# A change to a kernel

A Trainium2 kernel in raw Bass. Each change is traced through the code before it is run; then its result is given, and at the end why.

## The inputs

From the reference program:

~~~python
kernel_name = 'mk_macaron_d2_jaxref_r8_692c98'
~~~

The reference program's inputs, by name, type and shape:

~~~text
L0_attn_x: float32 [4, 1024, 128]
L0_attn_Wi: float32 [128, 128]
L0_attn_bi: float32 [128]
L0_attn_Wh: float32 [128, 128]
L0_attn_bh: float32 [128]
L0_ffn_w_up: float32 [512, 128]
L0_ffn_w_down: float32 [128, 512]
L1_attn_guidance_trajectories: float32 [64, 128]
L1_ffn_attn_mask: bool [512, 512]
L1_ffn_Wg: float32 [128, 16]
L1_ffn_Wq: float32 [16, 128, 64]
L1_ffn_bq: float32 [16, 64]
L1_ffn_Wkv: float32 [16, 128, 128]
L1_ffn_bkv: float32 [16, 128]
L1_ffn_Wo: float32 [16, 64, 128]
L1_ffn_bo: float32 [128]
L1_ffn_ln_g: float32 [128]
L1_ffn_ln_b: float32 [128]
~~~

## The kernel

This version passes the check below. Parts that the changes do not touch are left out, as marked.

~~~python
import math
from contextlib import ExitStack
import concourse.bass as bass
from concourse import mybir
fp32 = mybir.dt.float32
fp16 = mybir.dt.float16
bf16 = mybir.dt.bfloat16
ALU = mybir.AluOpType
ACT = mybir.ActivationFunctionType
P = 128
BATCH = 4
TIME = 1024
D = 128
FF = 512
BLOCKS = FF // P
STEPS = P // BATCH
TILES = TIME * BATCH // P
GUIDES = 64
WINDOW = 8
LN_EPS = 1e-5
RMS_EPS = 1e-8
MAG_EPS = 1e-6
WSUM_EPS = 1e-8
GUIDE = 0.4
HALF_MAX = 65504.0
LO = 2048.0
def build(nc, x, wup_t, wdown_t, wi_t, wh_t, b_i, b_h, guides, ln_g, ln_b, ident32, ident16, diag_mask,
          window_mats, window_eps, out):
    ctx = ExitStack()
    with ctx:
        def sb(name, shape, dt=fp32):
            return ctx.enter_context(nc.sbuf_tensor(name, shape, dt))
        def bank(name, dt=fp32):
            return ctx.enter_context(nc.psum_tensor(name, [P, 512], dt))
        def sem(name):
            return ctx.enter_context(nc.semaphore(name))
        X = sb("X", [P, TILES * D])
        up_w = sb("up_w", [P, FF], fp16)
        down_w = sb("down_w", [P, BLOCKS * D], fp16)
# ... lines 40 to 46 left out
        id32 = sb("id32", [P, P])
        id16 = sb("id16", [P, P], fp16)
        dmask = sb("dmask", [P, 2 * P])
# ... lines 50 to 58 left out
        p_mhalf = sb("p_mhalf", [P, 1])
        w32 = sb("w32", [P, 2, FF])
        wtmp = sb("wtmp", [P, 2, FF])
        wsign = sb("wsign", [P, FF])
        absum = sb("absum", [P, 2])
        warm = sb("warm", [P, 1])
        thr = sb("thr", [P, 4])
        rw32 = sb("rw32", [P, 2, P])
        rtmp = sb("rtmp", [P, 2, P])
        rbias = sb("rbias", [P, 2, P])
        rbias1 = sb("rbias1", [1, 2, P])
# ... lines 70 to 77 left out
        guess = [sb(f"guess{i}", [P, P], fp16) for i in range(2)]
        h_lo = [sb(f"h_lo{i}", [P, P], fp16) for i in range(2)]
        h_near = [sb(f"h_near{i}", [P, P], fp16) for i in range(2)]
        xi16 = sb("xi16", [P, P], fp16)
        F = {}
# ... lines 83 to 124 left out
        Z = [bank("Z0"), bank("Z1")]
        HF = bank("HF")
        U = [bank("U0"), bank("U1")]
        ZP = bank("ZP")
        DN = bank("DN")
        TA = bank("TA")
        T, A, T_pre = TA[:, 0:P], TA[:, 2 * P:2 * P + D + 1], DN[:, 0:P]
        S = {}
# ... lines 133 to 136 left out
        for n in ("lnbn", "lnmv", "lnr", "xn", "xnT", "xnhi", "xnlo", "hT", "x2",
# ... lines 138 to 140 left out
                  "vn", "v", "vhi", "vlo", "win", "wden", "wrec", "wscale", "x5", "n2bn", "n2mv", "n2r", "eps",
                  "n2t", "n2xb", "x6",
                  "z", "h", "near", "zp", "guess", "hlo", "xi", "xi16", "stored",
                  "in_x0", "in_x1", "in_x", "in_up", "in_down", "in_id", "in_mask", "in_r", "in_b1", "in_b", "in_g", "in_i16", "in_c", "in_ln",
                  "split", "stepT", "stepTs", "exT", "abs", "sign", "abs_down", "vgate", "shifts", "ghi", "glo", "wcol", "thr_sum", "thr", "tern", "below", "gprep", "gps", "gpe", "ones",
                  "pconst", "bsplit", "biased", "ones16", "lnready", "pads"):
            S[n] = sem(n)
        z_ready, h_ready, hlo_ready = S["z"], S["h"], S["hlo"]
        near_ready, zp_ready, guess_ready = S["near"], S["zp"], S["guess"]
        block = ctx.enter_context(nc.Block())
        def after(eng, name, n):
            if isinstance(n, int) and n <= 0:
                return
            eng.wait_ge(S[name], n)
        def tile_of(t):
            return X[:, bass.ds(t * D, D)]
        def stages(r, only=None):
            if only:
                return tuple(only == s for s in ("pre", "first", "traj", "last"))
            if isinstance(r, int):
                return (r + 1 < TILES, 0 <= r - 1 < TILES, 0 <= r - 2 < TILES, 0 <= r - 3 < TILES)
            return True, True, True, True
# ... lines 163 to 180 left out
        def mixed(r):
            return DN[:, 0:P] if r == TILES else x2[1 - r % 2][:]
        def post_T(r):
            return ZP[:, 0:P] if isinstance(r, int) and r == TILES else T
        def down_bank(s, n):
            if s == "pre":
                return DN
            return Z[1] if isinstance(n, int) and n == TILES else U[0]
        def step_of(r):
            if isinstance(r, int) and r >= TILES:
                return (Z[0] if r == TILES else U[1])[:, 0:P]
            return diff[:]
        def is_last(r):
            return isinstance(r, int) and r == TILES + 1
        def scores(r, width, stage):
            if is_last(r):
                return (HF if stage == 1 else Z[1])[:, 0:width]
            return A[:, 0:width]
        def unit_bank(r):
            return DN[:, 0:P] if r == TILES + 1 else T
        def pre_count(r):
            return min(r + 2, TILES) if isinstance(r, int) else r + 2
        @block.sync
        def _(sp):
            def moves(r, par, k, only=None):
                _, _, traj, last = stages(r, only)
                n_b, n_c = r - 1, r - 2
                row, col = (r - 3) * P, (r - 3) * D
                if k == 6 and traj and r < TILES:
                    after(sp, "emb", n_b)
                    sp.dma_start(emb_before[BATCH:P, :], emb[par][0:P - BATCH, :]).then_inc(S["shift"], 16)
                    if r == 2:
                        sp.dma_start(emb_before[0:BATCH, :], emb[par][0:BATCH, :]).then_inc(S["shift"], 16)
                if k == 12 and traj and r < TILES - 1:
                    after(sp, "diff", n_b)
                    sp.dma_start(emb_before[0:BATCH, :], emb[par][P - BATCH:P, :]).then_inc(S["shift"], 16)
                if k == 10 and last:
                    after(sp, "x6", n_c)
                    sp.dma_start(out[bass.ds(row, P), :], X[:, bass.ds(col, D)]).then_inc(S["stored"], 16)
            sp.dma_start(X[:, 0:D], x[0:P, :]).then_inc(S["in_x0"], 16)
            sp.dma_start(w32[:, 0, :], wup_t).then_inc(S["in_up"], 16)
            sp.dma_start(w32[:, 1, :].rearrange("p (b d) -> p b d", b=BLOCKS),
                         wdown_t.rearrange("(b p) d -> p b d", p=P)).then_inc(S["in_down"], 16)
            sp.dma_start(id32[:], ident32).then_inc(S["in_id"], 16)
            sp.dma_start(rw32[:, 0, :], wi_t).then_inc(S["in_r"], 16)
            sp.dma_start(rw32[:, 1, :], wh_t).then_inc(S["in_r"], 16)
            sp.dma_start(rbias1[:, 0, :], b_i).then_inc(S["in_b1"], 16)
            sp.dma_start(rbias1[:, 1, :], b_h).then_inc(S["in_b1"], 16)
            sp.dma_start(dmask[:], diag_mask).then_inc(S["in_mask"], 16)
            for c in range(4):
                lo, hi = max(c * TILES // 4, 1), (c + 1) * TILES // 4
                sp.dma_start(X[:, lo * D:hi * D].rearrange("p (n d) -> p n d", d=D),
                             x[lo * P:hi * P, :].rearrange("(n p) d -> p n d", p=P)).then_inc(S["in_x" if c else "in_x1"], 16)
                if c == 0:
                    sp.dma_start(id16[:], ident16).then_inc(S["in_i16"], 16)
                    sp.dma_start(g32[:], guides).then_inc(S["in_g"], 16)
                    sp.dma_start(half_g[:], ln_g.partition_broadcast(P)).then_inc(S["in_ln"], 16)
                    sp.dma_start(half_b[:], ln_b.partition_broadcast(P)).then_inc(S["in_ln"], 16)
            sp.dma_start(rbias[:, 0, :], b_i[0].partition_broadcast(P)).then_inc(S["in_b"], 16)
            sp.dma_start(rbias[:, 1, :], b_h[0].partition_broadcast(P)).then_inc(S["in_b"], 16)
            sp.dma_start(weps[:], window_eps).then_inc(S["in_c"], 16)
            sp.dma_start(wmats[:], window_mats).then_inc(S["in_c"], 16)
            def iteration(r, par):
                for k in range(STEPS):
                    moves(r, par, k)
            for r in range(2, TILES):
                iteration(r, r % 2)
            for r, stage, k in after_recurrence():
                moves(r, r % 2, k, stage)
            sp.wait_ge(S["stored"], 16 * TILES)
        @block.gpsimd
        def _(pool):
            nc.gpsimd.memset(p_half[:], 0.5).then_inc(S["pconst"], 1)
            nc.gpsimd.memset(p_mhalf[:], -0.5).then_inc(S["pconst"], 1)
            nc.gpsimd.memset(ones16[:], 1.0).then_inc(S["ones16"], 1)
            nc.gpsimd.memset(guide_hat[:], 0.0).then_inc(S["pads"], 1)
            nc.gpsimd.memset(guide_val[:], 0.0).then_inc(S["pads"], 1)
            pool.wait_ge(S["pconst"], 2)
            def bias_parts():
                pool.wait_ge(S["in_b"], 32)
                nc.gpsimd.tensor_tensor(bsum[:], rbias[:, 0, :], rbias[:, 1, :], ALU.add).then_inc(S["bsplit"], 1)
                pool.wait_ge(S["bsplit"], 1)
                nc.gpsimd.tensor_copy(bpart[:, 0, :], bsum[:]).then_inc(S["bsplit"], 1)
                pool.wait_ge(S["bsplit"], 2)
                nc.gpsimd.tensor_tensor(brest[:], bsum[:], bpart[:, 0, :], ALU.subtract).then_inc(S["bsplit"], 1)
                pool.wait_ge(S["bsplit"], 3)
                nc.gpsimd.tensor_copy(bpart[:, 1, :], brest[:]).then_inc(S["bsplit"], 1)
                pool.wait_ge(S["bsplit"], 4)
                nc.gpsimd.tensor_tensor(bpart[:, 2, :], brest[:], bpart[:, 1, :], ALU.subtract).then_inc(S["bsplit"], 1)
                pool.wait_ge(S["in_id"], 16)
                pool.wait_ge(S["bsplit"], 5)
                for row in range(3):
                    nc.gpsimd.tensor_tensor(bpart[:, row, :], bpart[:, row, :],
                                            id32[:, row:row + 1].to_broadcast([P, P]),
                                            ALU.mult).then_inc(S["bsplit"], 1)
                pool.wait_ge(S["bsplit"], 7)
                nc.gpsimd.tensor_tensor(bias_rows[:], bpart[:, 0, :], bpart[:, 1, :], ALU.add).then_inc(S["bsplit"], 1)
                pool.wait_ge(S["bsplit"], 9)
                nc.gpsimd.tensor_tensor(bias_rows[:], bias_rows[:], bpart[:, 2, :], ALU.add).then_inc(S["biased"], 1)
            def g_low(s, n, half):
                f = F[s]
                after(pool, s + f"g{half}", n)
                b = slice(2 * half, 2 * half + 2)
                nc.gpsimd.tensor_tensor(
                    f["g_parts"][:, b, 1, :], f["g"][:, half * 256:half * 256 + 256].rearrange("p (b c) -> p b c", b=2),
                    f["g_parts"][:, b, 0, :], ALU.subtract).then_inc(S[s + f"glo{half}"], 1)
            def root(dst, src, exponent, need, made, n):
                after(pool, need, n)
                nc.gpsimd.tensor_tensor(dst, src, exponent, ALU.pow).then_inc(S[made], 1)
            def fill(r, par, k, only=None):
# ... lines 291 to 332 left out
                if k == 22 and r == 0:
                    bias_parts()
                if k == 0 and r == 0:
                    pool.wait_ge(S["in_id"], 16)
                    nc.gpsimd.tensor_scalar(minus_before[:, 0:BATCH], id32[:, P - BATCH:P], -1.0, None,
                                            ALU.mult).then_inc(S["shifts"], 1)
                    nc.gpsimd.memset(minus_before[:, BATCH:P], 0.0).then_inc(S["shifts"], 1)
                    nc.gpsimd.tensor_scalar(minus_four[:, 0:BATCH], id32[:, 0:BATCH], 1.0, None,
                                            ALU.mult).then_inc(S["shifts"], 1)
                    nc.gpsimd.tensor_tensor(minus_four[:, BATCH:P], id32[:, BATCH:P], id32[:, 0:P - BATCH],
                                            ALU.subtract).then_inc(S["shifts"], 1)
                q = 2 if r == TILES - 1 else 0
                if k == 25 - q and first:
# ... lines 346 to 353 left out
            def iteration(r, par):
                for k in range(STEPS):
                    fill(r, par, k)
# ... lines 357 to 361 left out
        def _(act):
            def step(r, par, k):
                cols = slice(BATCH * k, BATCH * k + BATCH)
                if not (r == 0 and k == 0):
                    act.wait_ge(z_ready, r * STEPS + k)
                nc.scalar.activation(HF[:, cols], Z[par][:, cols], ACT.Tanh).then_inc(h_ready, 1)
                nc.scalar.activation(h_near[par][:, cols], Z[par][:, cols], ACT.Tanh).then_inc(near_ready, 1)
            def foresee(r, par, k):
                cols = slice(BATCH * k, BATCH * k + BATCH)
                first = r == 0 and k == 0
                if first:
                    act.wait_ge(S["xi16"], 1)
                else:
                    act.wait_ge(zp_ready, r * STEPS + (k + 1))
                nc.scalar.activation(guess[par][:, cols], (Z[par] if first else ZP)[:, cols],
                                     ACT.Tanh).then_inc(guess_ready, 1)
            def high(dst, src, need, made, n, scale=1.0):
                after(act, need, n)
                nc.scalar.activation(dst, src, ACT.Copy, scale=scale).then_inc(S[made], 1)
            def gelu_high(s, n, half, told):
                after(act, s + f"up{half}", n)
                done = nc.scalar.activation(F[s]["g_parts"][:, 2 * half:2 * half + 2, 0, :],
                                            U[half][:, 0:256].rearrange("p (b c) -> p b c", b=2), ACT.Gelu)
                if told:
                    done.then_inc(S[s + "ghi"], 1)
            def gelu_full(s, n, half):
                nc.scalar.activation(F[s]["g"][:, half * 256:half * 256 + 256], U[half][:, 0:256],
                                     ACT.Gelu).then_inc(S[s + f"g{half}"], 1)
            def fill(r, par, k, only=None):
                pre, first, traj, last = stages(r, only)
                n_pre, n_a, n_b, n_c = r + 2, r, r - 1, r - 2
                if k == 0 and r == -1:
                    act.wait_ge(S["in_up"], 16)
                    nc.scalar.activation(wtmp[:, 0, :], w32[:, 0, :], ACT.Abs,
                                         accum_out=absum[:, 0:1]).then_inc(S["abs"], 1)
                    nc.scalar.activation(wsign[:], w32[:, 0, :], ACT.Sign).then_inc(S["sign"], 1)
                if k == 2 and r == -1:
                    act.wait_ge(S["in_down"], 16)
                    nc.scalar.activation(wtmp[:, 1, :], w32[:, 1, :], ACT.Abs,
                                         accum_out=absum[:, 1:2]).then_inc(S["abs_down"], 1)
                if k == 3 and pre:
                    high(F["pre"]["a_hi"][:], T_pre, "prexsT", "prea_hi", n_pre)
                if k == 7 and pre:
                    gelu_high("pre", n_pre, 0, r == -1)
                if k == 8 and first:
                    high(F["post"]["a_hi"][:], post_T(r), "postxsT", "posta_hi", n_a)
                if k == 9 and pre:
                    gelu_full("pre", n_pre, 0)
                if k == 10 and pre:
                    gelu_high("pre", n_pre, 1, r == -1)
                if k == 11 and pre:
                    gelu_full("pre", n_pre, 1)
                if k == 12 and traj:
                    after(act, "diff", n_b)
                    nc.scalar.activation(sq_junk[:], step_of(r), ACT.Square, accum_out=mag2[:]).then_inc(S["mag2"], 1)
                if k == 14 and traj and is_last(r):
                    high(step_T[:], Z[0][:, 0:P], "stepT", "stepTs", 1)
                if k == 13 and first:
                    gelu_high("post", n_a, 0, r == TILES)
                if k == 14 and first:
                    gelu_full("post", n_a, 0)
                if k == 15 and traj:
                    after(act, "mag", n_b)
                    nc.scalar.activation(mw[par][:], mag[:], ACT.Tanh, scale=2.0).then_inc(S["mw"], 1)
                if k == 16 and first:
                    gelu_high("post", n_a, 1, r == TILES)
                if k == 17 and traj and not is_last(r):
                    high(u_hi[:], unit_bank(r), "unitT", "uhi", n_b)
                if k == 28 and traj and is_last(r):
                    high(gate_hi[:], v[par][:, D:D + 1], "vgate", "ghi", n_b, 1.0 / LO)
                if k == 18 and first:
                    gelu_full("post", n_a, 1)
                if k == 20 and traj and is_last(r):
                    after(act, "dots", n_b)
                    after(act, "imag", n_b)
                    nc.scalar.activation(th[:, 0:GUIDES], HF[:, 0:GUIDES], ACT.Tanh, scale=imag[:]).then_inc(S["th"], 1)
                if k == 20 and traj and not is_last(r):
                    after(act, "dots", n_b)
                    nc.scalar.activation(th[:], scores(r, P, 1), ACT.Tanh).then_inc(S["th"], 1)
                if k == 25 and pre:
                    high(xn_hi[:], T, "xnT", "xnhi", n_pre)
                if k == 27 and traj and is_last(r):
                    high(ex_hi[0:GUIDES, :], ZP[0:GUIDES, 0:P], "exT", "exhi", 1)
                if k == 27 and traj and not is_last(r):
                    high(ex_hi[:], ex[:], "ex", "exhi", n_b)
                if k == 31 and traj and not is_last(r):
                    high(v_hi[par][:], v[par][:], "v", "vhi", n_b, 1.0 / LO)
            def turn(r, par, k):
                fill(r, par, k)
                n, side = (r, par) if k + 1 < STEPS else (r + 1, 1 - par)
                if 0 <= n < TILES:
                    foresee(n, side, (k + 1) % STEPS)
                    step(n, side, (k + 1) % STEPS)
# ... lines 455 to 462 left out
        def _(dve):
            def step(r, par, k):
                cols = slice(BATCH * k, BATCH * k + BATCH)
                dve.wait_ge(h_ready, r * STEPS + (k + 1))
                nc.vector.tensor_tensor(h_lo[par][:, cols], HF[:, cols], guess[par][:, cols],
                                        ALU.subtract).then_inc(hlo_ready, 1)
            def stats(bn, src, made):
                nc.vector.bn_stats(bn[:, 0:6], src).then_inc(S[made], 1)
            def aggr(dst, src, need, made, n):
                after(dve, need, n)
                nc.vector.bn_aggr(dst, src).then_inc(S[made], 1)
            def aggr_pair(f, made, part, n):
                after(dve, made[:-2] + "bn", n)
                nc.vector.bn_aggr(f["mv"][:, part, :], f["bn"][:, 0:9 if part else 6]).then_inc(S[made], 1)
            def normalise(dst, src, mean, scale, need, made, n):
                after(dve, need, n)
                nc.vector.tensor_scalar(dst, src, mean, scale, ALU.subtract, ALU.mult).then_inc(S[made], 1)
            def gained(dst, src, mv, need, made, n):
                after(dve, need, n)
                nc.vector.scalar_tensor_tensor(dst, src, mv[:, 0:1], half_g[:], ALU.subtract,
                                               ALU.mult).then_inc(S[made], 1)
            def low(dst, src, hi, need, made, n):
                after(dve, need, n)
                nc.vector.tensor_tensor(dst, src, hi, ALU.subtract).then_inc(S[made], 1)
            def window_den(total, e_col):
                nc.vector.tensor_tensor(wden[:], total, weps[:, e_col:e_col + 1], ALU.max).then_inc(S["wden"], 1)
            def window_rec(n):
                after(dve, "wden", n)
                nc.vector.reciprocal(wrec[:], wden[:]).then_inc(S["wrec"], 1)
            def window_scale(n):
                after(dve, "wrec", n)
                nc.vector.tensor_tensor(wscale[:], wrec[:], gscale[:], ALU.mult).then_inc(S["wscale"], 1)
            def ffn_den(s, n):
                f = F[s]
                after(dve, s + "sd", n)
                nc.vector.scalar_tensor_tensor(f["den"][:], f["sd"][:, 1:2], RMS_EPS, f["sd"][:, 0:1],
                                               ALU.mult, ALU.add).then_inc(S[s + "den"], 1)
            def ffn_scale(s, n):
                f = F[s]
                after(dve, s + "den", n)
                nc.vector.reciprocal(f["scale"][:], f["den"][:]).then_inc(S[s + "scale"], 1)
            def g_low(s, n, half):
                f = F[s]
                after(dve, s + f"g{half}", n)
                b = slice(2 * half, 2 * half + 2)
                nc.vector.tensor_tensor(
                    f["g_parts"][:, b, 1, :], f["g"][:, half * 256:half * 256 + 256].rearrange("p (b c) -> p b c", b=2),
                    f["g_parts"][:, b, 0, :], ALU.subtract).then_inc(S[s + f"glo{half}"], 1)
            def sum_squares(s, n):
                f = F[s]
                after(dve, s + "gram", n)
                nc.vector.scalar_tensor_tensor(f["junk"][:], down_bank(s, n)[:, P:3 * P], 1.0, dmask[:], ALU.mult, ALU.mult,
                                               accum_out=f["ss"][:]).then_inc(S[s + "ss"], 1)
            def out_den(s, n):
                f = F[s]
                after(dve, s + "rms", n)
                nc.vector.tensor_scalar(f["rden"][:], f["rms"][:], 2.0 / math.sqrt(FF), 2.0 * RMS_EPS,
                                        ALU.mult, ALU.add).then_inc(S[s + "rden"], 1)
            def out_scale(s, n):
                f = F[s]
                after(dve, s + "rden", n)
                nc.vector.reciprocal(f["rs"][:], f["rden"][:]).then_inc(S[s + "rs"], 1)
            def ffn_out(s, n, dst, res):
                f = F[s]
                after(dve, s + "rs", n)
                nc.vector.scalar_tensor_tensor(dst, down_bank(s, n)[:, 0:P], f["rs"][:], res, ALU.mult,
                                               ALU.add).then_inc(S[s + "y"], 1)
            def fill(r, par, k, only=None):
                pre, first, traj, last = stages(r, only)
# ... lines 532 to 535 left out
                if r < 0:
# ... lines 537 to 546 left out
                    if k == 6:
                        low(fp["a_lo"][:], T_pre, fp["a_hi"][:], "prea_hi", "prea_lo", 1)
                    if k == 9:
                        g_low("pre", 1, 0)
                    if k == 10:
                        g_low("pre", 1, 1)
                        split_high()
                        split_rest(0)
                    if k == 18:
                        dve.wait_ge(S["in_x1"], 16)
                        stats(fp["bn"], tile_of(1), "prebn")
                        split_rest(1)
# ... lines 559 to 665 left out
                    nc.vector.tensor_scalar(v[pb][:, D:D + 1], mw[pb][:], LO, None, ALU.mult).then_inc(S["vgate"], 1)
# ... lines 667 to 685 left out
                        ffn_out("pre", n_pre, x1[1 - par][:], tile_of(r + 1))
# ... lines 687 to 774 left out
            def residual(p, n):
                after(dve, "n1t", n)
                after(dve, "n1r", n)
                nc.vector.scalar_tensor_tensor(x4[p][:], N1["t"][:], N1["r"][:], N1["xb"][:], ALU.mult,
                                               ALU.add).then_inc(S["x4"], 1)
# ... lines 780 to 796 left out
            def turn(r, par, k):
                if r == -1:
                    first_tile(k)
                prepare_guides(r, k)
                fill(r, par, k)
                n, side = (r, par) if k + 1 < STEPS else (r + 1, 1 - par)
                if 0 <= n < TILES:
                    step(n, side, (k + 1) % STEPS)
            def thresholds(i):
                dve.wait_ge(S["thr_sum"], i + 1)
                for sign in (0, 1)[:i + 1]:
                    nc.vector.tensor_scalar(thr[:, 2 * sign + i:2 * sign + i + 1], (A, HF)[i][:, 0:1],
                                            (0.5 - sign) / (FF * D), None, ALU.mult).then_inc(S["thr"], 1)
            def up_weights():
                dve.wait_ge(S["sign"], 1)
                dve.wait_ge(S["thr"], 1)
                for c in (slice(0, FF // 2), slice(FF // 2, FF)):
                    nc.vector.scalar_tensor_tensor(up_w[:, c], wtmp[:, 0, c], thr[:, 0:1], wsign[:, c], ALU.is_gt,
                                                   ALU.mult).then_inc(S["tern"], 1)
            def down_weights():
                dve.wait_ge(S["thr"], 3)
                nc.vector.tensor_scalar(wtmp[:, 1, :], w32[:, 1, :], thr[:, 3:4], None, ALU.is_lt).then_inc(S["below"], 1)
                dve.wait_ge(S["below"], 1)
                nc.vector.scalar_tensor_tensor(down_w[:], w32[:, 1, :], thr[:, 1:2], wtmp[:, 1, :], ALU.is_gt,
                                               ALU.subtract).then_inc(S["tern"], 1)
            def split_high():
                dve.wait_ge(S["in_b1"], 32)
                nc.vector.tensor_tensor(bias[:], rbias1[0:1, 0, :], rbias1[0:1, 1, :], ALU.add).then_inc(S["tern"], 1)
                dve.wait_ge(S["in_r"], 32)
                nc.vector.tensor_scalar(wh_low[:], rw32[:, 1, :], HALF_MAX, -HALF_MAX, ALU.min,
                                        ALU.max).then_inc(S["tern"], 1)
                for i, w in enumerate((wi_parts, wh_parts)):
                    nc.vector.tensor_copy(w[:, 0, :], rw32[:, i, :]).then_inc(S["split"], 1)
            def split_rest(part):
                for i, w in enumerate((wi_parts, wh_parts)):
                    dve.wait_ge(S["split"], 2 * part + 1 + i)
                    if part == 0:
                        nc.vector.tensor_tensor(rtmp[:, i, :], rw32[:, i, :], w[:, 0, :],
                                                ALU.subtract).then_inc(S["split"], 1)
                    if part == 1:
                        nc.vector.tensor_copy(w[:, 1, :], rtmp[:, i, :]).then_inc(S["split"], 1)
                    if part == 2:
                        nc.vector.tensor_tensor(w[:, 2, :], rtmp[:, i, :], w[:, 1, :],
                                                ALU.subtract).then_inc(S["tern"], 1)
            def first_tile(k):
                if k == 0:
                    dve.wait_ge(S["in_x0"], 16)
                if k == 5:
                    thresholds(0)
                    up_weights()
                if k == 8:
                    thresholds(1)
                    down_weights()
                if k == 16:
                    dve.wait_ge(S["in_mask"], 16)
            def prepare_guides(r, k):
                if (r, k) == (0, 6):
                    dve.wait_ge(S["in_g"], 16)
                    dve.wait_ge(S["pads"], 2)
                    nc.vector.tensor_tensor(gwork[:], g32[:], g32[:], ALU.mult).then_inc(S["gprep"], 1)
# ... lines 857 to 866 left out
                    nc.vector.tensor_scalar(gone[0:1, 1:2], gone[0:1, 0:1], 1.0, None, ALU.max).then_inc(S["gprep"], 1)
                if (r, k) == (0, 18):
                    dve.wait_ge(S["gpe"], 2)
                    nc.vector.tensor_copy(gmax2[:], A[:, 64:65]).then_inc(S["gprep"], 1)
# ... lines 871 to 873 left out
                    nc.vector.tensor_scalar(gsm[:, 3:4], gsm[:, 2:3], RMS_EPS, None, ALU.max).then_inc(S["gprep"], 1)
# ... lines 875 to 882 left out
                    nc.vector.tensor_scalar(gwork[:], g32[:], gsm[:, 4:5], None, ALU.mult).then_inc(S["gprep"], 1)
                if (r, k) == (0, 30):
                    nc.vector.tensor_copy(guide_val[0:GUIDES, 0, 0:D], gval[:]).then_inc(S["gprep"], 1)
# ... lines 886 to 899 left out
                    nc.vector.tensor_copy(guide_hat[:, 0, 0:GUIDES], A[:, 0:GUIDES]).then_inc(S["gprep"], 1)
# ... lines 901 to 905 left out
                    nc.vector.tensor_copy(ghat32[:], A[:, 0:GUIDES]).then_inc(S["gprep"], 1)
# ... lines 907 to 909 left out
                    nc.vector.tensor_copy(wmat32[:], wmats[:, 1, :]).then_inc(S["gprep"], 1)
# ... lines 911 to 923 left out
        def _(pe):
            def mm(dst, stationary, moving, start, stop):
                return nc.tensor.matmul(dst, stationary, moving, start=start, stop=stop, skip_group_check=True)
            def loaded(dst, stationary, moving, start, stop):
                return nc.tensor.add_instruction(mybir.InstMatmult(
                    name=nc.get_next_instruction_name(), start_tensor_calc=start, stop_tensor_calc=stop,
                    ldweights=False, bass_skip_group_check=True, tile_size=(P, P), tile_position=(0, 0),
                    engine=nc.tensor.engine, ins=[nc.tensor.lower_ap(moving), nc.tensor.lower_ap(stationary)],
                    outs=[nc.tensor.lower_ap(dst)]))
            def before(par, k):
                end = BATCH * k if k else P
                return par if k else 1 - par, slice(end - BATCH, end)
            def input_copy(r, k):
                if r == 0:
                    pe.wait_ge(S["xi16"], 1)
                else:
                    pe.wait_ge(guess_ready, r * STEPS)
                return mm(ZP[:, 0:P], id16[:], xi16[:], True, False)
            def ahead_step(r, par, k):
                cols = slice(BATCH * k, BATCH * k + BATCH)
                side, last = before(par, k)
                nc.tensor.ldweights(wh_low[:])
                pe.wait_ge(near_ready, r * STEPS + k)
                loaded(ZP[:, cols], wh_low[:], h_near[side][:, last], False, True).then_inc(zp_ready, 1)
                for part in (2, 1, 0):
                    mm(Z[par][:, cols], wh_parts[:, part, :], guess[side][:, last], False, False)
            def low_step(r, par, k):
                cols = slice(BATCH * k, BATCH * k + BATCH)
                side, last = before(par, k)
                if k == 11 and r >= 1:
                    after(pe, "preg0", min(r + 2, TILES))
                nc.tensor.ldweights(wh_low[:])
                pe.wait_ge(hlo_ready, r * STEPS + k)
                loaded(Z[par][:, cols], wh_low[:], h_lo[side][:, last], False, True).then_inc(z_ready, 1)
            def up(s, n, i):
                b, part = i // 2, i % 2
                if s == "post" and i == 4:
                    after(pe, "preg1", min(n + 2, TILES))
                if i == 0:
                    after(pe, s + "a_lo", n)
                a = F[s]["a_lo" if part else "a_hi"]
                last = mm(U[b // 2][:, (b % 2) * P:(b % 2) * P + P], up_w[:, b * P:b * P + P], a[:], part == 0,
                          part == 1)
                if i in (3, 7):
                    last.then_inc(S[s + f"up{i // 4}"], 1)
            def down(s, n, i):
                b, part = i // 2, i % 2
                if i in (0, 4):
                    after(pe, s + f"glo{i // 4}", n)
                mm(down_bank(s, n)[:, 0:P], F[s]["g_parts"][:, b, part, :], down_w[:, b * D:b * D + D], i == 0, i == 7)
            def gram(s, b, opens=True):
                g = F[s]["g_parts"]
                last = mm(down_bank(s, 0)[:, P:3 * P], g[:, b, 0, :], g[:, b, :, :].rearrange("p a c -> p (a c)"),
                          opens and b == 0, b == BLOCKS - 1)
                if b == BLOCKS - 1:
                    last.then_inc(S[s + "gram"], 1)
            def down_and_gram(s, n):
                g, d = F[s]["g_parts"], down_bank(s, n)
                def down_hi(b):
                    mm(d[:, 0:P], g[:, b, 0, :], down_w[:, b * D:b * D + D], False, False)
                def gram_hi(b):
                    mm(d[:, P:2 * P], g[:, b, 0, :], g[:, b, 0, :], b == 0, False)
                for half in (0, 1):
                    after(pe, s + "ghi", half + 1)
                    gram_hi(2 * half)
                    gram_hi(2 * half + 1)
                    if s == "post":
                        down_hi(2 * half)
                        down_hi(2 * half + 1)
                if s == "pre":
                    pe.wait_ge(S["tern"], 3)
                    for b in range(BLOCKS):
                        down_hi(b)
                for b in range(BLOCKS):
                    if b in (0, 2):
                        after(pe, s + f"glo{b // 2}", n)
                    mm(d[:, 0:P], g[:, b, 1, :], down_w[:, b * D:b * D + D], False, False)
                    last = mm(d[:, 2 * P:3 * P], g[:, b, 0, :], g[:, b, 1, :], False, b == BLOCKS - 1)
                last.then_inc(S[s + "gram"], 1)
            def transpose(src, need, n, made, dst):
                after(pe, need, n)
                nc.tensor.transpose(dst, src, id32[:]).then_inc(S[made], 1)
            def biases(par):
                mm(Z[1 - par][:, 0:P], bias_rows[:], ones16[:], True, False)
            def first_biases(i):
                mm(Z[i][:, 0:P], bias[:], ones32[0:1, :], True, False)
            def input_product(n, par, i):
                if i in (0, 3):
                    after(pe, "xnlo" if i else "xnhi", n)
                w, a = [(wi_parts[:, 2, :], xn_hi[:]), (wi_parts[:, 1, :], xn_hi[:]), (wi_parts[:, 0, :], xn_hi[:]),
                        (wi_parts[:, 1, :], xn_lo[:]), (wi_parts[:, 0, :], xn_lo[:])][i]
                last = mm(Z[1 - par][:, 0:P], w, a, False, False)
                if i == 4:
                    last.then_inc(S["xi"], 1)
            def fill(r, par, k, only=None):
# ... lines 1019 to 1043 left out
                if k == 1 and last and r <= TILES:
# ... lines 1045 to 1049 left out
                    if not whole:
                        mm(scores(r, w, 2), wmats[:, 2, :], v_hi[1 - pc][:, 0:w], False, False)
                        done = mm(scores(r, w, 2), wmats[:, 3, :], v_lo[1 - pc][:, 0:w], False, True)
                    done.then_inc(S["win"], 1)
                if k == 2 and pre:
                    if r == -1:
                        pe.wait_ge(S["in_id"], 16)
                    transpose(F["pre"]["xs"][:], "x2" if first else "prexs", r if first else r + 2, "prexsT", T_pre)
                if k == 4 and pre and r > 0:
                    if r == 1:
# ... lines 1060 to 1062 left out
                if k in (5, 6) and pre:
                    if r == -1:
                        pe.wait_ge(S["tern"], k - 4)
                    for i in range(4):
                        up("pre", r + 2, 4 * (k - 5) + i)
# ... lines 1068 to 1121 left out
                    gram("post", 2 * halves.index(k), r < TILES - 1)
                    gram("post", 2 * halves.index(k) + 1)
                if r == -1 and k == 19:
                    pe.wait_ge(S["tern"], 4)
                    first_biases(0)
                    first_biases(1)
                if k == 24 and pre:
                    if r in (0, 1):
                        pe.wait_ge(S["gprep"], 18 if r else 6)
                    transpose(xn[:], "xn", r + 2, "xnT", T)
                if k == 26 and pre:
                    if r == -1:
                        pe.wait_ge(S["tern"], 7)
                    for i in range(4):
                        input_product(r + 2, par, i)
                if k == 27 and pre:
                    input_product(r + 2, par, 4)
                if k == 26 and traj and is_last(r):
                    after(pe, "ex", r - 1)
                    nc.tensor.transpose(ZP[0:GUIDES, 0:P], ex[:, 0:GUIDES], id32[:]).then_inc(S["exT"], 1)
                if k == 28 and traj and is_last(r):
                    after(pe, "exlo", r - 1)
# ... lines 1144 to 1165 left out
                    nc.tensor.transpose(A[0:1, 0:GUIDES], gsm[:, 1:2], id32[0:GUIDES, 0:GUIDES]).then_inc(S["gpe"], 1)
# ... lines 1167 to 1171 left out
                    nc.tensor.transpose(A[:, 0:GUIDES], gwork[:], id32[0:GUIDES, 0:GUIDES]).then_inc(S["gpe"], 1)
# ... lines 1173 to 1214 left out
def kernel(**inputs):
# ... lines 1216 to 1240 left out
    args = [nc.dram_tensor(n, a.shape, mybir.dt.from_np(a.dtype), kind="ExternalInput").ap() for n, a in arrays.items()]
    out = nc.dram_tensor("result", (TIME * BATCH, D), fp32, kind="ExternalOutput").ap()
# ... lines 1243 to 1247 left out
~~~

## The check

Each version is built for the chip and then run in the instruction-level simulator with its race detector on. The run must end, and the outputs must be finite and agree with the reference within bounds. A version can fail by a data race, a semaphore race, a deadlock, NaN or inf, wrong values, a read of memory that it has not written, or a refusal by the build. The simulator fills memory that was never written with NaN and refuses most reads of bytes that still belong to an earlier tile.

## Change 1, to the kernel above

~~~diff
--- before.py
+++ after.py
@@ -59,10 +59,10 @@
         p_mhalf = sb("p_mhalf", [P, 1])
         w32 = sb("w32", [P, 2, FF])
         wtmp = sb("wtmp", [P, 2, FF])
-        wsign = sb("wsign", [P, FF])
+        wsign = sb("wsign", [P, 2, FF])
         absum = sb("absum", [P, 2])
         warm = sb("warm", [P, 1])
-        thr = sb("thr", [P, 4])
+        thr = sb("thr", [P, 2])
         rw32 = sb("rw32", [P, 2, P])
         rtmp = sb("rtmp", [P, 2, P])
         rbias = sb("rbias", [P, 2, P])
@@ -141,8 +141,8 @@
                   "vn", "v", "vhi", "vlo", "win", "wden", "wrec", "wscale", "x5", "n2bn", "n2mv", "n2r", "eps",
                   "n2t", "n2xb", "x6",
                   "z", "h", "near", "zp", "guess", "hlo", "xi", "xi16", "stored",
-                  "in_x0", "in_x1", "in_x", "in_up", "in_down", "in_id", "in_mask", "in_r", "in_b1", "in_b", "in_g", "in_i16", "in_c", "in_ln",
-                  "split", "stepT", "stepTs", "exT", "abs", "sign", "abs_down", "vgate", "shifts", "ghi", "glo", "wcol", "thr_sum", "thr", "tern", "below", "gprep", "gps", "gpe", "ones",
+                  "in_x0", "in_x1", "in_x", "in_up", "in_down", "ident", "in_mask", "in_r", "in_b1", "in_b", "in_g", "in_i16", "in_c", "in_ln",
+                  "split", "stepT", "stepTs", "exT", "abs", "sign", "abs_down", "down", "vgate", "shifts", "ghi", "glo", "wcol", "thr_sum", "thr", "tern", "gprep", "gps", "gpe", "ones",
                   "pconst", "bsplit", "biased", "ones16", "lnready", "pads"):
             S[n] = sem(n)
         z_ready, h_ready, hlo_ready = S["z"], S["h"], S["hlo"]
@@ -186,6 +186,8 @@
             if s == "pre":
                 return DN
             return Z[1] if isinstance(n, int) and n == TILES else U[0]
+        def gram_bank(s, n):
+            return Z[1] if s == "pre" and n == 1 else down_bank(s, n)
         def step_of(r):
             if isinstance(r, int) and r >= TILES:
                 return (Z[0] if r == TILES else U[1])[:, 0:P]
@@ -219,13 +221,12 @@
                     sp.dma_start(out[bass.ds(row, P), :], X[:, bass.ds(col, D)]).then_inc(S["stored"], 16)
             sp.dma_start(X[:, 0:D], x[0:P, :]).then_inc(S["in_x0"], 16)
             sp.dma_start(w32[:, 0, :], wup_t).then_inc(S["in_up"], 16)
+            sp.dma_start(rbias1[:, 0, :], b_i).then_inc(S["in_b1"], 16)
+            sp.dma_start(rbias1[:, 1, :], b_h).then_inc(S["in_b1"], 16)
             sp.dma_start(w32[:, 1, :].rearrange("p (b d) -> p b d", b=BLOCKS),
                          wdown_t.rearrange("(b p) d -> p b d", p=P)).then_inc(S["in_down"], 16)
-            sp.dma_start(id32[:], ident32).then_inc(S["in_id"], 16)
             sp.dma_start(rw32[:, 0, :], wi_t).then_inc(S["in_r"], 16)
             sp.dma_start(rw32[:, 1, :], wh_t).then_inc(S["in_r"], 16)
-            sp.dma_start(rbias1[:, 0, :], b_i).then_inc(S["in_b1"], 16)
-            sp.dma_start(rbias1[:, 1, :], b_h).then_inc(S["in_b1"], 16)
             sp.dma_start(dmask[:], diag_mask).then_inc(S["in_mask"], 16)
             for c in range(4):
                 lo, hi = max(c * TILES // 4, 1), (c + 1) * TILES // 4
@@ -250,6 +251,10 @@
             sp.wait_ge(S["stored"], 16 * TILES)
         @block.gpsimd
         def _(pool):
+            nc.gpsimd.memset(id32[:], 1.0).then_inc(S["ident"], 1)
+            pool.wait_ge(S["ident"], 1)
+            nc.gpsimd.affine_select(id32[:], id32[:], [[-1, P]], ALU.is_equal, 0.0, base=0,
+                                    channel_multiplier=1).then_inc(S["ident"], 1)
             nc.gpsimd.memset(p_half[:], 0.5).then_inc(S["pconst"], 1)
             nc.gpsimd.memset(p_mhalf[:], -0.5).then_inc(S["pconst"], 1)
             nc.gpsimd.memset(ones16[:], 1.0).then_inc(S["ones16"], 1)
@@ -267,7 +272,7 @@
                 nc.gpsimd.tensor_copy(bpart[:, 1, :], brest[:]).then_inc(S["bsplit"], 1)
                 pool.wait_ge(S["bsplit"], 4)
                 nc.gpsimd.tensor_tensor(bpart[:, 2, :], brest[:], bpart[:, 1, :], ALU.subtract).then_inc(S["bsplit"], 1)
-                pool.wait_ge(S["in_id"], 16)
+                pool.wait_ge(S["ident"], 2)
                 pool.wait_ge(S["bsplit"], 5)
                 for row in range(3):
                     nc.gpsimd.tensor_tensor(bpart[:, row, :], bpart[:, row, :],
@@ -333,7 +338,7 @@
                 if k == 22 and r == 0:
                     bias_parts()
                 if k == 0 and r == 0:
-                    pool.wait_ge(S["in_id"], 16)
+                    pool.wait_ge(S["ident"], 2)
                     nc.gpsimd.tensor_scalar(minus_before[:, 0:BATCH], id32[:, P - BATCH:P], -1.0, None,
                                             ALU.mult).then_inc(S["shifts"], 1)
                     nc.gpsimd.memset(minus_before[:, BATCH:P], 0.0).then_inc(S["shifts"], 1)
@@ -370,7 +375,7 @@
                 cols = slice(BATCH * k, BATCH * k + BATCH)
                 first = r == 0 and k == 0
                 if first:
-                    act.wait_ge(S["xi16"], 1)
+                    act.wait_ge(S["xi"], 1)
                 else:
                     act.wait_ge(zp_ready, r * STEPS + (k + 1))
                 nc.scalar.activation(guess[par][:, cols], (Z[par] if first else ZP)[:, cols],
@@ -394,13 +399,14 @@
                     act.wait_ge(S["in_up"], 16)
                     nc.scalar.activation(wtmp[:, 0, :], w32[:, 0, :], ACT.Abs,
                                          accum_out=absum[:, 0:1]).then_inc(S["abs"], 1)
-                    nc.scalar.activation(wsign[:], w32[:, 0, :], ACT.Sign).then_inc(S["sign"], 1)
-                if k == 2 and r == -1:
+                    nc.scalar.activation(wsign[:, 0, :], w32[:, 0, :], ACT.Sign).then_inc(S["sign"], 1)
                     act.wait_ge(S["in_down"], 16)
                     nc.scalar.activation(wtmp[:, 1, :], w32[:, 1, :], ACT.Abs,
                                          accum_out=absum[:, 1:2]).then_inc(S["abs_down"], 1)
                 if k == 3 and pre:
                     high(F["pre"]["a_hi"][:], T_pre, "prexsT", "prea_hi", n_pre)
+                if k == 3 and r == -1:
+                    nc.scalar.activation(wsign[:, 1, :], w32[:, 1, :], ACT.Sign).then_inc(S["sign"], 1)
                 if k == 7 and pre:
                     gelu_high("pre", n_pre, 0, r == -1)
                 if k == 8 and first:
@@ -511,7 +517,7 @@
             def sum_squares(s, n):
                 f = F[s]
                 after(dve, s + "gram", n)
-                nc.vector.scalar_tensor_tensor(f["junk"][:], down_bank(s, n)[:, P:3 * P], 1.0, dmask[:], ALU.mult, ALU.mult,
+                nc.vector.scalar_tensor_tensor(f["junk"][:], gram_bank(s, n)[:, P:3 * P], 1.0, dmask[:], ALU.mult, ALU.mult,
                                                accum_out=f["ss"][:]).then_inc(S[s + "ss"], 1)
             def out_den(s, n):
                 f = F[s]
@@ -525,6 +531,8 @@
             def ffn_out(s, n, dst, res):
                 f = F[s]
                 after(dve, s + "rs", n)
+                if s == "pre" and n == 1:
+                    dve.wait_ge(S["down"], 1)
                 nc.vector.scalar_tensor_tensor(dst, down_bank(s, n)[:, 0:P], f["rs"][:], res, ALU.mult,
                                                ALU.add).then_inc(S[s + "y"], 1)
             def fill(r, par, k, only=None):
@@ -547,12 +555,16 @@
                     if k == 6:
                         low(fp["a_lo"][:], T_pre, fp["a_hi"][:], "prea_hi", "prea_lo", 1)
                     if k == 9:
+                        thresholds(1)
+                        down_weights(0)
                         g_low("pre", 1, 0)
                     if k == 10:
                         g_low("pre", 1, 1)
+                        down_weights(1)
+                    if k == 18:
                         split_high()
                         split_rest(0)
-                    if k == 18:
+                    if k == 21:
                         dve.wait_ge(S["in_x1"], 16)
                         stats(fp["bn"], tile_of(1), "prebn")
                         split_rest(1)
@@ -804,21 +816,20 @@
                     step(n, side, (k + 1) % STEPS)
             def thresholds(i):
                 dve.wait_ge(S["thr_sum"], i + 1)
-                for sign in (0, 1)[:i + 1]:
-                    nc.vector.tensor_scalar(thr[:, 2 * sign + i:2 * sign + i + 1], (A, HF)[i][:, 0:1],
-                                            (0.5 - sign) / (FF * D), None, ALU.mult).then_inc(S["thr"], 1)
+                nc.vector.tensor_scalar(thr[:, i:i + 1], (A, HF)[i][:, 0:1], 0.5 / (FF * D), None,
+                                        ALU.mult).then_inc(S["thr"], 1)
             def up_weights():
                 dve.wait_ge(S["sign"], 1)
                 dve.wait_ge(S["thr"], 1)
                 for c in (slice(0, FF // 2), slice(FF // 2, FF)):
-                    nc.vector.scalar_tensor_tensor(up_w[:, c], wtmp[:, 0, c], thr[:, 0:1], wsign[:, c], ALU.is_gt,
+                    nc.vector.scalar_tensor_tensor(up_w[:, c], wtmp[:, 0, c], thr[:, 0:1], wsign[:, 0, c], ALU.is_gt,
                                                    ALU.mult).then_inc(S["tern"], 1)
-            def down_weights():
-                dve.wait_ge(S["thr"], 3)
-                nc.vector.tensor_scalar(wtmp[:, 1, :], w32[:, 1, :], thr[:, 3:4], None, ALU.is_lt).then_inc(S["below"], 1)
-                dve.wait_ge(S["below"], 1)
-                nc.vector.scalar_tensor_tensor(down_w[:], w32[:, 1, :], thr[:, 1:2], wtmp[:, 1, :], ALU.is_gt,
-                                               ALU.subtract).then_inc(S["tern"], 1)
+            def down_weights(half):
+                dve.wait_ge(S["sign"], 2)
+                dve.wait_ge(S["thr"], 2)
+                c = slice(half * FF // 2, half * FF // 2 + FF // 2)
+                nc.vector.scalar_tensor_tensor(down_w[:, c], wtmp[:, 1, c], thr[:, 1:2], wsign[:, 1, c], ALU.is_gt,
+                                               ALU.mult).then_inc(S["tern"], 1)
             def split_high():
                 dve.wait_ge(S["in_b1"], 32)
                 nc.vector.tensor_tensor(bias[:], rbias1[0:1, 0, :], rbias1[0:1, 1, :], ALU.add).then_inc(S["tern"], 1)
@@ -844,9 +855,6 @@
                 if k == 5:
                     thresholds(0)
                     up_weights()
-                if k == 8:
-                    thresholds(1)
-                    down_weights()
                 if k == 16:
                     dve.wait_ge(S["in_mask"], 16)
             def prepare_guides(r, k):
@@ -956,16 +964,17 @@
                 pe.wait_ge(hlo_ready, r * STEPS + k)
                 loaded(Z[par][:, cols], wh_low[:], h_lo[side][:, last], False, True).then_inc(z_ready, 1)
             def up(s, n, i):
-                b, part = i // 2, i % 2
+                half, part, second = i // 4, i // 2 % 2, i % 2
+                b = 2 * half + second
                 if s == "post" and i == 4:
                     after(pe, "preg1", min(n + 2, TILES))
-                if i == 0:
-                    after(pe, s + "a_lo", n)
+                if i in (0, 2):
+                    after(pe, s + ("a_lo" if part else "a_hi"), n)
                 a = F[s]["a_lo" if part else "a_hi"]
-                last = mm(U[b // 2][:, (b % 2) * P:(b % 2) * P + P], up_w[:, b * P:b * P + P], a[:], part == 0,
-                          part == 1)
+                last = mm(U[half][:, second * P:second * P + P], up_w[:, b * P:b * P + P], a[:],
+                          i % 4 == 0, part == 1)
                 if i in (3, 7):
-                    last.then_inc(S[s + f"up{i // 4}"], 1)
+                    last.then_inc(S[s + f"up{half}"], 1)
             def down(s, n, i):
                 b, part = i // 2, i % 2
                 if i in (0, 4):
@@ -978,28 +987,37 @@
                 if b == BLOCKS - 1:
                     last.then_inc(S[s + "gram"], 1)
             def down_and_gram(s, n):
-                g, d = F[s]["g_parts"], down_bank(s, n)
-                def down_hi(b):
-                    mm(d[:, 0:P], g[:, b, 0, :], down_w[:, b * D:b * D + D], False, False)
-                def gram_hi(b):
-                    mm(d[:, P:2 * P], g[:, b, 0, :], g[:, b, 0, :], b == 0, False)
-                for half in (0, 1):
-                    after(pe, s + "ghi", half + 1)
-                    gram_hi(2 * half)
-                    gram_hi(2 * half + 1)
-                    if s == "post":
-                        down_hi(2 * half)
-                        down_hi(2 * half + 1)
+                g, d, q = F[s]["g_parts"], down_bank(s, n), gram_bank(s, n)
+                def products(half, part, which):
+                    for b in (2 * half, 2 * half + 1):
+                        if which == "down":
+                            done = mm(d[:, 0:P], g[:, b, part, :], down_w[:, b * D:b * D + D], s == "pre" and b + part == 0, False)
+                        else:
+                            done = mm(q[:, (1 + part) * P:(2 + part) * P], g[:, b, 0, :], g[:, b, part, :],
+                                      b + part == 0, False)
+                    return done
+                after(pe, s + "ghi", 1)
+                products(0, 0, "gram")
+                if s == "post":
+                    products(0, 0, "down")
+                after(pe, s + "ghi", 2)
+                products(1, 0, "gram")
+                if s == "post":
+                    products(1, 0, "down")
+                else:
+                    pe.wait_ge(S["tern"], 3)
+                    products(0, 0, "down")
+                after(pe, s + "glo0", n)
+                products(0, 1, "gram")
+                products(0, 1, "down")
+                after(pe, s + "glo1", n)
+                if s == "post":
+                    products(1, 1, "down")
+                products(1, 1, "gram").then_inc(S[s + "gram"], 1)
                 if s == "pre":
-                    pe.wait_ge(S["tern"], 3)
-                    for b in range(BLOCKS):
-                        down_hi(b)
-                for b in range(BLOCKS):
-                    if b in (0, 2):
-                        after(pe, s + f"glo{b // 2}", n)
-                    mm(d[:, 0:P], g[:, b, 1, :], down_w[:, b * D:b * D + D], False, False)
-                    last = mm(d[:, 2 * P:3 * P], g[:, b, 0, :], g[:, b, 1, :], False, b == BLOCKS - 1)
-                last.then_inc(S[s + "gram"], 1)
+                    pe.wait_ge(S["tern"], 4)
+                    products(1, 0, "down")
+                    products(1, 1, "down").then_inc(S["down"], 1)
             def transpose(src, need, n, made, dst):
                 after(pe, need, n)
                 nc.tensor.transpose(dst, src, id32[:]).then_inc(S[made], 1)
@@ -1053,7 +1071,7 @@
                     done.then_inc(S["win"], 1)
                 if k == 2 and pre:
                     if r == -1:
-                        pe.wait_ge(S["in_id"], 16)
+                        pe.wait_ge(S["ident"], 2)
                     transpose(F["pre"]["xs"][:], "x2" if first else "prexs", r if first else r + 2, "prexsT", T_pre)
                 if k == 4 and pre and r > 0:
                     if r == 1:
@@ -1122,7 +1140,8 @@
                     gram("post", 2 * halves.index(k), r < TILES - 1)
                     gram("post", 2 * halves.index(k) + 1)
                 if r == -1 and k == 19:
-                    pe.wait_ge(S["tern"], 4)
+                    pe.wait_ge(S["tern"], 5)
+                    pe.wait_ge(S["press"], 1)
                     first_biases(0)
                     first_biases(1)
                 if k == 24 and pre:
@@ -1131,7 +1150,7 @@
                     transpose(xn[:], "xn", r + 2, "xnT", T)
                 if k == 26 and pre:
                     if r == -1:
-                        pe.wait_ge(S["tern"], 7)
+                        pe.wait_ge(S["tern"], 8)
                     for i in range(4):
                         input_product(r + 2, par, i)
                 if k == 27 and pre:
~~~

### Trace

1. The hunks in order.
 - `wsign` becomes `[P, 2, FF]` and `thr` becomes `[P, 2]`.
 - Semaphores `in_id` and `below` go; `ident` and `down` come.
 - `gram_bank` gives `Z[1]` for pre tile 1.
 - Sync: bias rows load earlier and the `id32` load goes.
 - Pool: `memset` and `affine_select` make `id32`; two waits move to `ident`.
 - ACT: the first `foresee` waits `xi`; abs of the down weights moves and a sign of the down weights is added.
 - DVE: `sum_squares` reads `gram_bank`; `ffn_out` waits `down`; the k=8 work moves to 9 and 10, splits to 18 and 21; one threshold per matrix.
 - PE: `up` is reordered, `down_and_gram` rewritten, `ident`, `tern` and `press` waits changed.

2. Space and semaphores. `wsign` grows by 2 KiB per partition and `thr` shrinks by 8 bytes. Two semaphores leave and two arrive, so the count is unchanged. Does a printed line still use `in_id` or `below`? Each printed use is replaced. Closed for the printed text.

3. `id32` on Pool. `memset(id32, 1.0)` takes `ident` to 1; `pool.wait_ge(S["ident"], 1)`; then `affine_select` takes it to 2. With pattern `[[-1, P]]` and multiplier 1 the index is p - j, so `is_equal` keeps 1.0 on the diagonal and fills 0.0 elsewhere, on the usual reading of the arguments. The Trainium skill does not say how this instruction reads them. The PE waits `ident` 2 before its k=2 transpose, and the Pool readers wait 2 as well. Only Pool increments, with a wait between. Every later PE transpose follows that wait in queue order.

4. Ternary weights. `thresholds(0)` writes `thr[:, 0:1]` and `thresholds(1)` writes `thr[:, 1:2]`, each with 0.5/(FF*D); `thr` ends at 2. `down_weights(half)` waits `sign` 2 and `thr` 2. Half 0 covers columns 0:256 (blocks 0, 1) and half 1 covers 256:512. (|w| > t) * sign(w) equals the removed (w > t) - (w < -t). Who writes `wtmp[:, 1]`? ACT at k=0, with `abs_down`; `thr_sum` 2, the sum over that result, stands between. `wsign[:, 1]` is written at k=3, and no later writer is printed.

5. Counts of `tern`. Up halves give 1, 2; down halves 3, 4; `bias` 5; `wh_low` 6; the two third parts 7, 8. PE waits are `k - 4` (1, 2) for up, 3 and 4 in `down_and_gram`, 5 before `first_biases`, 8 before the input products. All increments come from DVE in order. They agree.

6. `up` order. i=0: half 0, part 0, block 0, start True. i=1: block 1, part 0, columns P:2P, start False. Is i=1 adding to stale data? The Trainium skill's PSUM page says a first matmul clears the written-bits of the whole bank over the quadrants written, so i=1 overwrites. i=2 and i=3 add the low parts, and i=3 increments `up0`. i=4..7 repeat this in `U[1]`. The values hold. Blocks 0 and 1 need only `tern` 1, satisfied at k=5.

7. `up` waits. i=0 now waits `a_hi` instead of `a_lo`. Could `U` still be in use? For post, `low_step` at k=11 waits `preg0`, and i=4 waits `preg1`, covering the pre reads by ACT. For pre, the DVE read of `U[0]` by post `ffn_out` was formerly covered by `a_lo`. Now the k=2 transpose waits `x2` with count r; its producer is in left-out lines. The printed chain does not contradict an order there.

8. `down_and_gram` for pre, n=1: `q` is `Z[1]`, `d` is `DN`. Gram block 0 starts and clears `Z[1]`; block 1, then 2 and 3, add into P:2P. The crossed products for part 1 go to 2P:3P, where bits are clear, so block 0 overwrites and 1 to 3 add. In `DN`, block 0 part 0 has start True; the rest add: (0,0), (0,1), (1,0), (1,1). All eight are present. `T_pre` in the same `DN` was already read, since `up` waited `a_lo`.

9. Post, n=TILES: both are `Z[1]`. The first gram clears the bank; down never starts and so overwrites, then adds. `products(1, 1, "down")` precedes the last gram, which carries the increment, so one semaphore covers both; the Trainium skill's TensorE page has matmuls complete in program order. No group has stop True, and that flag has no effect by the PSUM page.

10. Does `ffn_out` for pre read `DN` early? It waits `down` 1, from the last down matmul. Is `Z[1]` overwritten before `sum_squares` has read it? PE waits `press` 1 before `first_biases(1)`.

11. Cycles. PE in `down_and_gram` waits `tern` 3, `glo0`, `glo1`, `tern` 4; DVE issues exactly half 0, `g_low` 0, `g_low` 1, half 1 at k=9 and 10, and waits there only for `thr_sum`, `sign`, `preg0`, `preg1`. No loop. The gram increment comes before the `tern` 4 wait. PE k=19 waits `press`; DVE reaches `sum_squares` after `gram` and `in_mask` (k=16). Its own step is left out, as is that of `split_rest(2)`, which must follow `split_rest(1)`, now at k=21. Not decided by printed lines.

12. First `foresee`. ACT formerly waited `xi16`, now `xi` 1, the increment of the fifth input product. The values in `Z[0]` columns 0:4 are complete then, so tanh reads finished data. Who makes `xi16`? The ACT code printed has no such write and Pool cannot read PSUM, so DVE, presumably reading `Z[0]`. Then ACT and DVE both read that bank without order between them.

13. Is that a fault in this check? By the PSUM page two engines reading one bank × quadrant together collide on hardware. As memory accesses they are two reads with no write between, so no value can change by order. Whether the simulator's detector counts paired reads as a bank conflict is not shown. Do writes follow unordered? PE's next writes to `Z[0]` follow `input_copy`, which waits `xi16`, so the DVE read is ended before them. The suspicion stays open for paired reads only.

14. Weighing. Arithmetic, counts and waits agree throughout. The riskiest new access is the ACT read of `Z[0]` beside the DVE read for `xi16`; PE writes are kept away by `pe.wait_ge(S["xi16"], 1)`. If it fails, a bank conflict there comes first, ahead of a possible hang over the left-out split step. The forecast leans to a pass.

Verdict before the run: it passes the check (chance of passing: 64 in 100).

### Result

The version failed with a data race.

~~~text
PsumBankConflict: PSUM bank conflict (core 0): Activation READ(Z0) and the earlier DVE READ(Z0) both use PSUM bank 0, partitions 0-31, and nothing orders them: the earlier instruction is DVE instruction #44 and engine Activation is only synchronized with DVE instructions through #42.
Prior Instruction I-7490 : DVE TensorScalarPtr wait:S[xi]>=1 out=[dt.float16@xi16_set:[[128, 128], [1, 128]]] in=[dt.float32@Z0_set:[[512, 128], [1, 128]], 65504, -65504] op0=AluOpType.min reverse0=False op1=AluOpType.max reverse1=False apply_transpose=False is_tensor_scalar_addr=False is_scalar_tensor_tensor=False is_tensor_tensor_scan=False negate_second_output=False  update:S[xi16]++1
Current Instruction I-1333 : ACT Activation wait:S[xi]>=1 out=[dt.float16@guess0_set:[[128, 128], [1, 4]]] in=[dt.float32@Z0_set:[[512, 128], [1, 4]], 0, 1, 0] func=ActivationFunctionType.Tanh  update:S[guess]++1
~~~

## Trying a fix

Step 12 found it: Activation I-1333 and DVE I-7490 both wait `xi` 1 and read `Z0`, bank 0. DVE #44 raises `xi16`; ACT has DVE only through #42. Restoring ACT's `xi16` wait supplies the order; delaying DVE instead would hold up PE's `input_copy`.

~~~diff
--- before.py
+++ after.py
@@ -376,5 +376,5 @@
                 first = r == 0 and k == 0
                 if first:
-                    act.wait_ge(S["xi"], 1)
+                    act.wait_ge(S["xi16"], 1)
                 else:
                     act.wait_ge(zp_ready, r * STEPS + (k + 1))
~~~

DVE raises `xi16` when its read of `Z0` is done, and that read itself waits `xi`, so one wait orders ACT after DVE and after PE's products. The first `step` follows in ACT's queue and is covered too. DVE needs nothing from ACT's first `foresee` to make `xi16`, so no cycle appears. What remains is a fault in the steady loop, such as the new `up` order; the per-step `hlo_ready` waits make that unlikely. Chance of passing: 88 in 100.

The patched version passed the check.

The run confirms that the restored `xi16` wait cures the conflict; the patched version was not run on a chip. It takes back one line of the change and gives up the overlap of ACT's first `foresee` with DVE's clamp. The rest of the change stays and passes with it, though no hunk was tested alone. The DVE clamp stands in left-out lines: its wait and its increment are read from the message, and that the restored wait closes no cycle is shown by the run.

## Why change 1 failed

The Trainium skill's PSUM page decides the case: no two engines may access one bank and quadrant at once, reads against reads included. Before the change, the `xi16` wait kept ACT behind the DVE read. On a chip, reads that overlap can raise `PSUM_COLLISION` and mostly return wrong data, as that page measured; whether this single pair would overlap was not run.

The trace in hindsight. Step 12 found the exact pair and said that nothing orders ACT and DVE. Step 13 then went wrong: "As memory accesses they are two reads with no write between, so no value can change by order." The PSUM page cited in that step says otherwise for colliding reads: elements are replaced by values from a later column. The step also left open whether the detector counts paired reads. The page's rule includes reads against reads, so the unordered pair should have been weighed as the likely failure. Step 14 forecast a pass over an open conflict and rested on `pe.wait_ge(S["xi16"], 1)`, which orders PE writes and says nothing about ACT against DVE. Its sentence "Arithmetic, counts and waits agree throughout." is false for the ACT wait of step 12.

Step 14 also set a possible hang over the left-out split step beside the conflict; the patched version keeps those lines and passes. Step 11's list of the DVE waits at k=9 and 10 leaves out `dve.wait_ge(S["thr"], 2)`, which DVE itself satisfies, so its finding of no loop stands.

To carry over. When a wait that guards a PSUM access is moved to an earlier semaphore, list every access by another engine to the same bank and quadrant and check that something still orders it against this one; two unordered reads conflict too.
